# A change to a kernel

A Trainium2 kernel in raw Bass. Each change is traced through the code before it is run; then its result is given, and at the end why.

## The inputs

From the reference program:

~~~python
kernel_name = 'mk_flamingo_gated_d2_seqx_r8_d25e2c'
~~~

The reference program's inputs, by name, type and shape:

~~~text
x: float32 [8, 128, 256]
ctx_2048: float32 [8, 128, 256]
g_xattn: float32 [2]
g_ffn: float32 [2]
L0_xattn_ssm_kernel: float32 [16, 256]
L0_xattn_D: float32 [16]
L0_ffn_w_gate: float32 [256, 64]
L0_ffn_w_shared_up: float32 [256, 128]
L0_ffn_w_shared_down: float32 [64, 256]
L0_ffn_w_up: float32 [64, 256, 64]
L0_ffn_w_down: float32 [64, 32, 256]
L1_xattn_time_decay: float32 [256]
L1_xattn_time_first: float32 [256]
L1_ffn_gate_weight: float32 [8, 256]
L1_ffn_w_gate: float32 [8, 176, 256]
L1_ffn_w_up: float32 [8, 176, 256]
L1_ffn_w_down: float32 [8, 256, 176]
L1_ffn_w_shared_gate: float32 [352, 256]
L1_ffn_w_shared_up: float32 [352, 256]
L1_ffn_w_shared_down: float32 [256, 352]
~~~

## The kernel

This version passes the check below. Parts that the changes do not touch are left out, as marked.

~~~python
from contextlib import ExitStack
import concourse.bass as bass
from concourse import mybir
F32 = mybir.dt.float32
F32R = mybir.dt.float32r
BF16 = mybir.dt.bfloat16
U32 = mybir.dt.uint32
I32 = mybir.dt.int32
ALU = mybir.AluOpType
ACT = mybir.ActivationFunctionType
AX = mybir.AxisListType
P = 128
B, R, C = 8, 128, 256
NT = C // P
HEADS, HD = 16, 8
HG = 4
NHG = HEADS // HG
KW = HD * HD
BLK = NT * HG
LN_EPS = 1e-5
KT = 3
CP = KT * P
# ... lines 23 to 32 left out
WD1 = [ES1 * min(CF1, H1 - a) for a in range(0, H1, CF1)]
CH1 = len(WD1)
UW1 = 2 * sum(WD1)
NK1 = sum(-(-w // P) for w in WD1)
Q1 = CH0 * B
L0 = 4
W0 = NT * UW0 + NK0 * C
NP0 = 16
PC0 = W0 // NP0
NPZ, NPL = 1, 5
GR1 = 4
NU1 = GR1 * B
PCU1 = NT * UW1 // NU1
ND1 = NK1
DPR = 3 * KT
D1_OVER = -(-DPR * C // (2 * CP))
DP0 = ND1 - KT - 1
DOWNS0 = [list(range(a, b)) for a, b in ((0, 0), (0, 0), (0, 2), (2, 4), (4, 7), (7, DP0))]
Z0_POOL = (0, 1, 2, 3)
LAG = 3
Q_END = Q1 + CH1 * B
DOWNS1 = [list(range(DP0 + a, DP0 + b)) for a, b in ((0, 2), (2, 2), (2, 3), (3, ND1 - DP0), (0, 0))]
PIECES0 = (1, 2, 4, 5)
SPLITS0 = (0, 1, 3, 4)
RT0, RT1 = 11, 11
WK = 10
PK = 2
Y0 = 4
S_GATE, S_TD, S_FS = 0, 4, 4 + NT
S_WG0 = S_FS + NT
S_WG1 = S_WG0 + NT * E0
SMALL = S_WG1 + NT * E1
def build(nc, small_d, x, ctx_t, ctx_rev, conv_pad, w0, w1, taps_d, out):
    es = ExitStack()
    with es:
        def sb(name, shape, dt=F32, stack=es):
            return stack.enter_context(nc.sbuf_tensor(name, shape, dt))
        def pb(name, shape):
            return es.enter_context(nc.psum_tensor(name, shape, F32))
        def sem(name):
            return es.enter_context(nc.semaphore(name))
        small = sb("small", [P, SMALL])
        gates_sb = small[:, S_GATE:S_GATE + 4]
        td = small[:, S_TD:S_TD + NT]
        fs = small[:, S_FS:S_FS + NT]
        wg0 = small[:, S_WG0:S_WG1].rearrange("p (t e) -> p t e", t=NT)
        wg1 = small[:, S_WG1:SMALL].rearrange("p (t e) -> p t e", t=NT)
# ... lines 80 to 85 left out
        ident = sb("ident", [P, P])
        tri = sb("tri", [P, P], BF16)
        ones = sb("ones", [P, P], BF16)
        iota0 = sb("iota0", [P, E0])
        nhalf = sb("nhalf", [P, B])
        gt = sb("gt", [P, 4])
        tdc = sb("tdc", [P, NT])
        etd = sb("etd", [P, NT])
        dc = sb("dc", [P, NT])
        umax = sb("umax", [P, NT])
        umin = sb("umin", [P, NT])
        c1 = sb("c1", [P, NT])
        c2 = sb("c2", [P, NT])
        bst = sb("bst", [P, 6])
        mv = sb("mv", [P, 2])
        ve = sb("ve", [P, 1])
        rs = sb("rs", [P, 1])
        xn = sb("xn", [P, C])
        a_stage = ExitStack()
        padded = sb("padded", [HEADS, 3 * P + 1], stack=a_stage)
        bstq = sb("bstq", [P, B, 6], stack=a_stage)
        mvq = sb("mvq", [P, B, 2], stack=a_stage)
# ... lines 108 to 122 left out
        w1u_lo = sb("w1u_lo", [P, NT * UW1], F32R)
        ct = sb("ct", [P, NT, B, R])
        sil = sb("sil", [P, CP])
        av = sb("av", [P, CP])
        hw = sb("hw", [P, 2, CP])
        hT_hi = sb("hT_hi", [P, 2, CP], F32R)
        hT_lo = sb("hT_lo", [P, 2, CP], F32R)
        ek = sb("ek", [P, NT, R])
        ev = sb("ev", [P, NT, R])
        sa = sb("sa", [P, NT, R + 1])
        sb_ = sb("sb_", [P, NT, R + 1])
        xn2 = sb("xn2", [P, C])
        yt = xn2[:, :].rearrange("p (t r) -> p t r", t=NT)
        eq = sb("eq", [P, TOP0, E0])
        xT = sb("xT", [P, NT, R])
        xT_hi = sb("xT_hi", [P, 2, NT, R], F32R)
        xT_lo = sb("xT_lo", [P, 2, NT, R], F32R)
        es0 = sb("es0", [P, E0])
        sc = sb("sc", [P, E0])
# ... lines 142 to 156 left out
        U = [pb(f"U{i}", [P, 2, 512]) for i in range(2)]
        HT = [pb(f"HT{i}", [P, 512]) for i in range(2)]
        DN = pb("DN", [P, 512])
        M0 = pb("M0", [P, 512])
        Y = [U[0][:, 0, :], U[0][:, 1, :], U[1][:, 0, :], U[1][:, 1, :]]
        M = [M0, HT[0], HT[1], DN] + Y
        TURN, LG, PS = M0[:, 0:C], M0[:, C:C + E0], M0[:, C + E0:C + 2 * E0]
        g1 = g[:, :, E0 - E1:E0 - E1 + ES1]
        LG1 = M0[:, C:C + E1]
        def up0(low, t, a, b):
            return (w0_hi, w0_lo)[low][:, t * UW0 + a:t * UW0 + b]
        def up1(low, t, a, b):
            return (w1u_hi, w1u_lo)[low][:, t * UW1 + a:t * UW1 + b]
        def down0(low, k):
            return (w0_hi, w0_lo)[low][:, NT * UW0 + k * C:NT * UW0 + (k + 1) * C]
        def down1_at(k):
            return (k // DPR) * UW0 + (k % DPR) * C
        def down1(low, k):
            return (w0_hi, w0_lo)[low][:, down1_at(k):down1_at(k) + C]
        ctx_in = [sem(f"ctx_in{i}") for i in range(NT)]
        x_in, small_in, ct_in, out_done = sem("x_in"), sem("small_in"), sem("ct_in"), sem("out_done")
        toep0_in, toep_in = sem("toep0_in"), sem("toep_in")
        w0_in = [sem(f"w0_in{i}") for i in range(L0)]
        w1_in = [sem(f"w1_in{i}") for i in range(L0)]
        down1_in = [sem(f"down1_in{j}") for j in range(CH1)]
        pad_in, with_d, taps_out = sem("pad_in"), sem("with_d"), sem("taps_out")
        memset_ok, const_ok, iota_ok = sem("memset_ok"), sem("const_ok"), sem("iota_ok")
        passed_dve, passed_pool = sem("passed_dve"), sem("passed_pool")
        setup_dve, setup_act = sem("setup_dve"), sem("setup_act")
        s0_hi, s0_lo = sem("s0_hi"), sem("s0_lo")
        s1_hi, s1_lo = sem("s1_hi"), sem("s1_lo")
        qstep, qvar_ok, qrstd_ok, qn_ok = sem("qstep"), sem("qvar_ok"), sem("qrstd_ok"), sem("qn_ok")
        qT_ps, qT_ok = sem("qT_ps"), sem("qT_ok")
        z_dve, z_pool, z0_pool = sem("z_dve"), sem("z_pool"), sem("z0_pool")
        conv_ps, oc_ok = sem("conv_ps"), sem("oc_ok")
        prod_ok = sem("prod_ok")
        oT_ps, x1_ok = sem("oT_ps"), sem("x1_ok")
        ln_step, var_ok, rstd_ok, xn_ok = sem("ln_step"), sem("var_ok"), sem("rstd_ok"), sem("xn_ok")
        xT_ps, xT_ok, xT_hi_ok, xT_lo_ok = sem("xT_ps"), sem("xT_ok"), sem("xT_hi_ok"), sem("xT_lo_ok")
        lg_ps, nmx_ok, exp_ok, route, mask_ok = sem("lg_ps"), sem("nmx_ok"), sem("exp_ok"), sem("route"), sem("mask_ok")
        pos_ps, g_ok, run_ok = sem("pos_ps"), sem("g_ok"), sem("run_ok")
        up_ps, sil_ok, av_ok, hw_ok = sem("up_ps"), sem("sil_ok"), sem("av_ok"), sem("hw_ok")
        hT_ps, hT_hi_ok, hT_lo_ok, down_ps = sem("hT_ps"), sem("hT_hi_ok"), sem("hT_lo_ok"), sem("down_ps")
        x2_ok, x4_ok, pad_ok, hpad_ok = sem("x2_ok"), sem("x4_ok"), sem("pad_ok"), sem("hpad_ok")
        ln2_step, var2_ok, rstd2_ok, xn2_ok = sem("ln2_step"), sem("var2_ok"), sem("rstd2_ok"), sem("xn2_ok")
        kT_ps, ek_ok, ev_ok, wk, pk = sem("kT_ps"), sem("ek_ok"), sem("ev_ok"), sem("wk"), sem("pk")
        y_ok, yT_ps, x3_ok = sem("y_ok"), sem("yT_ps"), sem("x3_ok")
        block = es.enter_context(nc.Block())
        def tiles(width):
            return -(-width // P)
        def width0(j, last=False):
            return WD0[j] if j < CH0 else (WD1 if last else WD0)[j - CH0]
        def width1(j):
            return WD1[j % CH1]
        def pieces0(columns):
            return -(-columns // PC0)
        def z_dve_count(hg, h):
            own = [i for i in range(HG) if i not in Z0_POOL]
            return HG + len(own) * (hg - 1) + own.index(h) + 1 if hg else h + 1
        def dyn(t, b):
            if isinstance(b, int):
                return t[:, b]
            return t[:, bass.ds(b, 1)].rearrange("p o c -> p (o c)")
        def ctx_of(b):
            if isinstance(b, int):
                return ct[:, :, b, :]
            return ct[:, :, bass.ds(b, 1), :].rearrange("p t o r -> p t (o r)")
        @block.sync
        def _(sp):
            def toeplitz(hg, signal):
                src = bass.AP(taps_d.tensor, hg * (HG * 3 * P), [[1, P], [3 * P, HG], [1, 2 * P]])
                sp.dma_start(tz[:, hg % 2], src).then_inc(signal, 16)
# ... lines 229 to 261 left out
        def _(pool):
# ... lines 263 to 273 left out
            def z_of(t, hg, h, signal):
                rows = cr[:, t, :, bass.ds(hg * (HG * HD) + h * HD, HD)]
                pool.tensor_tensor(z[:, t, h, :].rearrange("p (b i j) -> p b i j", b=B, i=HD),
                                   rows.unsqueeze(3).to_broadcast([P, B, HD, HD]),
                                   rows.unsqueeze(2).to_broadcast([P, B, HD, HD]), ALU.mult).then_inc(signal, 1)
            def low0(m):
                pool.wait_ge(s0_hi, m + 1)
                at = bass.ds(m * PC0, PC0)
                pool.tensor_tensor(w0_lo[:, at], w0_raw[:, at], w0_hi[:, at].bitcast(F32),
                                   ALU.subtract).then_inc(s0_lo, 1)
# ... lines 284 to 290 left out
            with pool.Fori(0, NHG - 1) as hg:
                for h in range(HG):
                    pool.wait_ge(conv_ps, BLK * hg + NT * (h + 1))
                    z_of(1, hg + 1, h, z_pool)
                    if h in Z0_POOL:
                        z_of(0, hg + 1, h, z0_pool)
                    if h < NPZ:
                        low0(NPZ * hg + h)
            for m in range(NPZ * (NHG - 1), NP0 - NPL):
                low0(m)
            def rstd(n):
                pool.wait_ge(var_ok, n + 1)
                pool.tensor_tensor(rs[:], ve[:], nhalf[:, 0:1], ALU.pow).then_inc(rstd_ok, 1)
            def rstd2(b):
                pool.wait_ge(var2_ok, b + 1)
                pool.tensor_tensor(rs2[:], ve2[:], nhalf[:, 0:1], ALU.pow).then_inc(rstd2_ok, 1)
            def xT_low(n, par):
                pool.wait_ge(xT_hi_ok, n + 1)
                pool.tensor_tensor(xT_lo[:, par], xT[:], xT_hi[:, par].bitcast(F32), ALU.subtract)\
                    .then_inc(xT_lo_ok, 1)
            def weigh(q, par, weights, experts, width):
                pool.wait_ge(av_ok, q + 1)
                if not (isinstance(q, int) and q < 2):
                    pool.wait_ge(hT_ps, q - 1)
                pool.tensor_tensor(hw[:, par, 0:width].rearrange("p (e h) -> p e h", e=experts),
                                   av[:, 0:width].rearrange("p (e h) -> p e h", e=experts),
                                   weights.unsqueeze(2).to_broadcast([P, experts, width // experts]), ALU.mult)\
                    .then_inc(hw_ok, 1)
            def weigh0(q, c, par):
                experts = WD0[c] // H0
                weigh(q, c % 2, g[:, par, c * CE0:c * CE0 + experts], experts, WD0[c])
            def weigh1(q, c, par):
                weigh(q, (CH1 * par + c) % 2, g1[:, par, :], ES1, WD1[c])
            def low_up1(m):
                pool.wait_ge(s1_hi, m + 1)
                at = bass.ds(m * PCU1, PCU1)
                pool.tensor_tensor(w1u_lo[:, at], w1_raw[:, at], w1u_hi[:, at].bitcast(F32),
                                   ALU.subtract).then_inc(s1_lo, 1)
            def own_terms(b):
                pool.wait_ge(ct_in, 16)
                pool.wait_ge(ek_ok, b + 1)
                pool.tensor_tensor(ev[:], ek[:], ctx_of(b), ALU.mult).then_inc(ev_ok, 1)
            def scaled_sum(b, s, count):
                pool.wait_ge(wk, WK * b + count)
                pool.tensor_tensor(s[:, :, 0:R], s[:, :, 0:R], c1[:].unsqueeze(2).to_broadcast([P, NT, R]),
                                   ALU.mult).then_inc(pk, 1)
            def divided(b):
                pool.wait_ge(kT_ps, b + 1)
                pool.sem_inc(passed_pool, 1)
                pool.tensor_copy(yt[:, :, 0:1], ctx_of(b)[:, :, 0:1]).then_inc(y_ok, 1)
                pool.wait_ge(wk, WK * b + WK)
                pool.tensor_tensor(yt[:, :, 1:R], ev[:, :, 1:R], ek[:, :, 1:R], ALU.mult).then_inc(y_ok, 1)
            def low_down1(k):
                pool.wait_ge(s1_hi, NU1 + k + 1)
                at = down1_at(k)
                pool.tensor_tensor(w0_lo[:, at:at + C], w0_raw[:, at:at + C], w0_hi[:, at:at + C].bitcast(F32),
                                   ALU.subtract).then_inc(s1_lo, 1)
            def step0(b, par, first, last):
                q = CH0 * b + LAG
                for k in range(CH0):
                    c, tile_par = (k + LAG) % CH0, par if k < CH0 - LAG else 1 - par
                    if k == 0:
                        if not first:
                            rstd2(b - 1)
                        rstd(b + 1)
                    if k == 1:
                        xT_low(b + 1, 1 - par)
                    if k == 3 and not first:
                        scaled_sum(b - 1, sb_, 2)
                    if k == CH0 - LAG:
                        pool.wait_ge(g_ok, b + 2)
                    if k == 5 and not first:
                        divided(b - 1)
                    (weigh1 if last and c < LAG else weigh0)(q + k, c, tile_par)
                    if k == 2 and not first:
                        own_terms(b - 1)
                    if k == 3 and not first:
                        scaled_sum(b - 1, sa, 4)
                    if last:
                        for m in DOWNS0[k]:
                            low_down1(m)
                    elif first and k > 1:
                        for m in (2 * k - 4, 2 * k - 3):
                            low_up1(m)
                    elif not first and k in PIECES0:
                        low_up1(GR1 * b + (GR1 + PIECES0.index(k)))
            rstd(0)
            low0(NP0 - NPL)
            xT_low(0, 0)
            for m in range(NP0 - NPL + 1, NP0):
                low0(m)
            pool.wait_ge(g_ok, 1)
            for c in range(LAG):
                weigh0(c, c, 0)
            step0(0, 0, True, False)
            with pool.Fori(0, (B - 2) // 2) as i:
                for k in range(2):
                    step0(2 * i + (k + 1), 1 - k, False, False)
            step0(B - 1, 1, False, True)
            def step1(b, par, first, last):
                q = CH1 * b + (Q1 + LAG)
                for k in range(CH1 if not last else CH1 - LAG):
                    if k == 0:
                        if first:
                            rstd2(B - 1)
                        if not last:
                            rstd(b + (B + 1))
                    if k == 1 and not last:
                        xT_low(b + (B + 1), 1 - par)
                    if k == 2 and first:
                        scaled_sum(B - 1, sb_, 2)
                        scaled_sum(B - 1, sa, 4)
                    if k == CH1 - LAG:
                        pool.wait_ge(g_ok, b + (B + 2))
                    if k == 4 and first:
                        divided(B - 1)
                    weigh1(q + k, (k + LAG) % CH1, par if k < CH1 - LAG else 1 - par)
                    if k == 1 and first:
                        own_terms(B - 1)
                    if first:
                        for m in DOWNS1[k]:
                            low_down1(m)
            step1(0, 0, True, False)
            with pool.Fori(0, (B - 2) // 2) as i:
                for k in range(2):
                    step1(2 * i + (k + 1), 1 - k, False, False)
            step1(B - 1, 1, False, True)
        @block.scalar
        def _(act):
            act.wait_ge(small_in, 16)
            act.activation(gt[:], gates_sb, ACT.Tanh).then_inc(setup_act, 1)
            act.wait_ge(setup_dve, 4)
            act.activation(etd[:], tdc[:], ACT.Exp).then_inc(setup_act, 1)
            act.wait_ge(setup_act, 2)
            act.activation(dc[:], etd[:], ACT.Exp, scale=-1.0).then_inc(setup_act, 1)
            act.activation(c1[:], umax[:], ACT.Exp, scale=-1.0).then_inc(setup_act, 1)
            act.activation(c2[:], umin[:], ACT.Exp).then_inc(setup_act, 1)
            for b in range(B):
                act.wait_ge(qT_ps, b + 1)
                act.activation(qt[:, :, b, :], M[b % 4][:, 0:C].rearrange("p (t r) -> p t r", t=NT),
                               ACT.Copy).then_inc(qT_ok, 1)
            for i in range(L0):
                act.wait_ge(w0_in[i], 16)
                for m in range(i * NP0 // L0, (i + 1) * NP0 // L0):
                    at = slice(m * PC0, (m + 1) * PC0)
                    act.activation(w0_hi[:, at], w0_raw[:, at], ACT.Copy).then_inc(s0_hi, 1)
            def turned(n, par):
                act.wait_ge(xT_ps, n + 1)
                act.activation(xT[:].rearrange("p t r -> p (t r)"), TURN, ACT.Copy).then_inc(xT_ok, 1)
                act.activation(xT_hi[:, par].rearrange("p t r -> p (t r)"), TURN, ACT.Copy).then_inc(xT_hi_ok, 1)
            def exp0(b):
                act.wait_ge(lg_ps, b + 1)
                act.activation(es0[:], LG, ACT.Exp, scale=-1.0).then_inc(exp_ok, 1)
            def exp1(b):
                act.wait_ge(nmx_ok, b + 1)
                act.activation(es0[:, 0:E1], LG1, ACT.Exp, bias=nmx[:, 0:1]).then_inc(exp_ok, 1)
            def ek_of(b):
                act.wait_ge(kT_ps, b + 1)
                act.activation(ek[:].rearrange("p t r -> p (t r)"), TURN, ACT.Exp).then_inc(ek_ok, 1)
            def silu(q, par, width):
                act.wait_ge(up_ps, q + 1)
                if not (isinstance(q, int) and q == 0):
                    act.wait_ge(av_ok, q)
                act.activation(sil[:, 0:width], U[par][:, 0, 0:width], ACT.Silu).then_inc(sil_ok, 1)
            def high(q, par, width):
                act.wait_ge(hT_ps, q + 1)
                if not (isinstance(q, int) and q < 2):
                    act.wait_ge(down_ps, q - 1)
                n = tiles(width) * P
                act.activation(hT_hi[:, par, 0:n], HT[par][:, 0:n], ACT.Copy).then_inc(hT_hi_ok, 1)
            def split_up1(m):
                at = bass.ds(m * PCU1, PCU1)
                act.activation(w1u_hi[:, at], w1_raw[:, at], ACT.Copy).then_inc(s1_hi, 1)
            def split_down1(k):
                if k % KT == 0:
                    act.wait_ge(down1_in[k // KT], 16)
                at = down1_at(k)
                act.activation(w0_hi[:, at:at + C], w0_raw[:, at:at + C], ACT.Copy).then_inc(s1_hi, 1)
            def step0(b, par, first, last):
                q = CH0 * b + LAG
                for k in range(CH0):
                    silu(q + k, (k + LAG) % 2, width0(k + LAG, last))
                    if k == 1:
                        turned(b + 1, 1 - par)
                    high(q + (k - 2), (k + LAG) % 2, width0(k + 1, last))
                    if last:
                        for m in DOWNS0[k]:
                            split_down1(m)
                    elif first and k > 1:
                        if k == 2:
                            act.wait_ge(w1_in[0], 16)
                        for m in (2 * k - 4, 2 * k - 3):
                            split_up1(m)
                    elif not first and k in SPLITS0:
                        split_up1(GR1 * b + (GR1 + SPLITS0.index(k)))
                    if k == 1:
                        if last:
                            exp1(0)
                        else:
                            exp0(b + 1)
                        if not first:
                            ek_of(b - 1)
# ... lines 493 to 529 left out
        def _(pe):
            def turn(dst, src):
                return pe.transpose(dst, src, ident[:])
            pe.wait_ge(const_ok, 4)
            def q_turn(b):
                pe.wait_ge(qn_ok, b + 1)
                if b >= 4:
                    pe.wait_ge(qT_ok, b - 3)
                for t in range(NT):
                    mm = turn(M[b % 4][:, t * P:(t + 1) * P], qn[:, b, t * P:(t + 1) * P])
                mm.then_inc(qT_ps, 1)
# ... lines 541 to 575 left out
            def pre(n):
                pe.wait_ge(xn_ok, n + 1)
                for t in range(NT):
                    mm = turn(TURN[:, t * P:(t + 1) * P], xn[:, t * P:(t + 1) * P])
                mm.then_inc(xT_ps, 1)
            def logits(n, w, dst):
                pe.wait_ge(xT_hi_ok, n + 1)
                if not (isinstance(n, int) and n == 0):
                    pe.wait_ge(exp_ok, n)
                for t in range(NT):
                    mm = pe.matmul(dst, xT[:, t, :], w[:, t, :], start=(t == 0), stop=(t == NT - 1))
                mm.then_inc(lg_ps, 1)
            def places(b):
                pe.wait_ge(mask_ok, b + 1)
                pe.wait_ge(run_ok, b + 1)
                pe.matmul(PS, tri[:], maskb[:], start=True, stop=False)
                pe.matmul(PS, ones[:], run[:], start=False, stop=True).then_inc(pos_ps, 1)
# ... lines 593 to 611 left out
            def turn_h(q, par, width):
                pe.wait_ge(hw_ok, q + 1)
                if not (isinstance(q, int) and q < 2):
                    pe.wait_ge(hT_lo_ok, q - 1)
                for k in range(tiles(width)):
                    mm = turn(HT[par][:, k * P:(k + 1) * P], hw[:, par, k * P:(k + 1) * P])
                mm.then_inc(hT_ps, 1)
            def down(q, par, c, widths, w, free=None):
                n, chunks = tiles(widths[c]), len(widths)
                if isinstance(q, int) and q < CH0:
# ... lines 622 to 632 left out
            def kT(b):
                pe.wait_ge(xn2_ok, b + 1)
                pe.wait_ge(xT_hi_ok, b + 3)
                for t in range(NT):
                    mm = turn(TURN[:, t * P:(t + 1) * P], xn2[:, t * P:(t + 1) * P])
                mm.then_inc(kT_ps, 1)
            def yT(b):
                pe.wait_ge(y_ok, 2 * b + 2)
                for t in range(NT):
                    mm = turn(TURN[:, t * P:(t + 1) * P], yt[:, t, :])
                mm.then_inc(yT_ps, 1)
            def step0(b, par, first, last):
                q = CH0 * b + LAG
                for k in range(CH0):
                    c = (k + LAG) % CH0
                    if k < CH0 - LAG:
                        up(q + k, b, par, c, c % 2, up0, WD0)
                    elif last:
                        if c == 0:
                            pe.wait_ge(s1_lo, NU1)
                        up(q + k, b + 1, 1 - par, c, c % 2, up1, WD1)
                    else:
                        up(q + k, b + 1, 1 - par, c, c % 2, up0, WD0)
                    turn_h(q + (k - 2), c % 2, width0(k + 1, last))
                    if k == 1:
                        pre(b + 1)
                    down(q + (k - LAG), (c + 1) % 2, k, WD0, down0, (x2_ok, b) if k == 0 and not first else None)
                    if k == 1:
                        if not first:
                            kT(b - 1)
                        logits(b + 1, wg1 if last else wg0, LG1 if last else LG)
                    if k == CH0 - LAG and not last:
                        places(b + 1)
                if not first:
                    yT(b - 1)
# ... lines 668 to 679 left out
            def step1(b, par, first, last):
                q = CH1 * b + (Q1 + LAG)
                for k in range(CH1 if not last else CH1 - LAG):
# ... lines 683 to 690 left out
                    down(q + (k - LAG), 1 - upar, k, WD1, down1,
                         None if k else (x2_ok, B) if first else (x4_ok, b))
                    if k == 1:
                        if first:
# ... lines 695 to 710 left out
        def _(dve):
            def after(ins, s, value):
                ins.then_inc(s, 1)
                dve.wait_ge(s, value)
                dve.sem_inc(passed_dve, 1)
            dve.wait_ge(pad_in, 16)
            dve.tensor_tensor(padded[:, P - 1:P], padded[:, P - 1:P], padded[:, 3 * P:3 * P + 1], ALU.add)\
                .then_inc(with_d, 1)
            dve.wait_ge(iota_ok, 1)
            dve.tensor_copy(iota0[:], iota_i[:]).then_inc(setup_dve, 1)
            dve.sem_inc(prod_ok, Y0)
            def z_of(hg, h):
                rows = cr[:, 0, :, bass.ds(hg * (HG * HD) + h * HD, HD)]
                dve.tensor_tensor(z[:, 0, h, :].rearrange("p (b i j) -> p b i j", b=B, i=HD),
                                  rows.unsqueeze(3).to_broadcast([P, B, HD, HD]),
                                  rows.unsqueeze(2).to_broadcast([P, B, HD, HD]), ALU.mult).then_inc(z_dve, 1)
            dve.wait_ge(ctx_in[0], 16)
            for h in range(HG):
                z_of(0, h)
            dve.wait_ge(x_in, 16)
            for b in range(B):
                dve.bn_stats(bstq[:, b, :], xs[:, b, :]).then_inc(qstep, 1)
            dve.wait_ge(qstep, B)
            for b in range(B):
                dve.bn_aggr(mvq[:, b, :], bstq[:, b, :]).then_inc(qstep, 1)
            dve.wait_ge(qstep, 2 * B)
            dve.tensor_scalar(veq[:], mvq[:, :, 1], LN_EPS, None, ALU.add).then_inc(qvar_ok, 1)
            dve.wait_ge(small_in, 16)
            dve.tensor_scalar(umax[:], fs, 0.0, None, ALU.max).then_inc(setup_dve, 1)
            dve.tensor_scalar(umin[:], fs, 0.0, None, ALU.min).then_inc(setup_dve, 1)
            dve.tensor_scalar(tdc[:], td, 80.0, None, ALU.min).then_inc(setup_dve, 1)
            dve.wait_ge(qrstd_ok, 1)
            for b in range(B):
                dve.tensor_scalar(qn[:, b, :], xs[:, b, :], mvq[:, b, 0:1], rsq[:, b:b + 1],
                                  ALU.subtract, ALU.mult).then_inc(qn_ok, 1)
            dve.wait_ge(qT_ok, B)
            def sum_rows(hg, k):
                h, t = k // NT, k % NT
                dve.wait_ge(prod_ok, BLK * hg + (k + 1 + Y0))
                dve.tensor_reduce(oc[:, t, :, bass.ds(hg * (HG * HD) + h * HD, HD)],
                                  prod[:, k % 4, :].rearrange("p (b i j) -> p b j i", b=B, i=HD),
                                  AX.X, ALU.add).then_inc(oc_ok, 1)
            def step(hg, last):
                for k in range(BLK):
# ... lines 755 to 759 left out
                    dve.tensor_tensor(prod[:, k % 4, :].rearrange("p (b i j) -> p b i j", b=B, i=HD),
                                      Y[k % Y0].rearrange("p (b i j) -> p b i j", b=B, i=HD),
                                      q.unsqueeze(3).to_broadcast([P, B, HD, HD]), ALU.mult)\
                        .then_inc(prod_ok, 1)
                    if t == NT - 1 and not last and h not in Z0_POOL:
# ... lines 765 to 772 left out
            def tile_of(b):
                return dyn(xs, b)
            def stats(n, b, ready, count):
                dve.wait_ge(ready, count)
                dve.sem_inc(passed_dve, 1)
                after(dve.bn_stats(bst[:], tile_of(b)), ln_step, 2 * n + 1)
                after(dve.bn_aggr(mv[:], bst[:]), ln_step, 2 * n + 2)
                dve.tensor_scalar(ve[:], mv[:, 1:2], LN_EPS, None, ALU.add).then_inc(var_ok, 1)
            def normed(n, b):
                if not (isinstance(n, int) and n == 0):
                    dve.wait_ge(xT_ps, n)
                dve.wait_ge(rstd_ok, n + 1)
                dve.tensor_scalar(xn[:], tile_of(b), mv[:, 0:1], rs[:, 0:1], ALU.subtract, ALU.mult)\
                    .then_inc(xn_ok, 1)
            def add_conv(b):
                dve.wait_ge(oT_ps, b + 1)
                dve.scalar_tensor_tensor(out=xs[:, b, :], in0=M[b][:, 0:C], scalar=gt[:, 0:1],
                                         in1=xs[:, b, :], op0=ALU.mult, op1=ALU.add).then_inc(x1_ok, 1)
            dve.wait_ge(setup_act, 5)
            add_conv(0)
            stats(0, 0, x1_ok, 1)
            add_conv(1)
            add_conv(2)
            normed(0, 0)
            for b in range(3, B):
                add_conv(b)
            dve.memset(run[:], 0.0).then_inc(run_ok, 1)
            dve.memset(sa[:, :, 0:1], 0.0).then_inc(pad_ok, 1)
            dve.memset(sb_[:, :, 0:1], 1.0).then_inc(pad_ok, 1)
            dve.memset(g[:, :, E0:ES0], 1.0).then_inc(pad_ok, 1)
            dve.wait_ge(pad_ok, 3)
            def best(top, experts, at):
                after(dve.max(v8[:], sc[:, 0:experts]), route, at + 1)
                after(dve.max_index(i8[:], v8[:], sc[:, 0:experts]), route, at + 2)
                after(dve.tensor_copy(f8[:], i8[:]), route, at + 3)
                dve.tensor_tensor(eq[:, 0:top, 0:experts],
                                  iota0[:, 0:experts].unsqueeze(1).to_broadcast([P, top, experts]),
                                  f8[:, 0:top].unsqueeze(2).to_broadcast([P, top, experts]),
                                  ALU.is_equal).then_inc(route, 1)
            def chosen(top, experts, at):
                dve.wait_ge(route, at + 4)
                after(dve.tensor_reduce(mask[:, 0:experts], eq[:, 0:top, 0:experts].rearrange("p k e -> p e k"),
                                        AX.X, ALU.add), route, at + 5)
            def route0(b):
                at = RT0 * b
                dve.wait_ge(exp_ok, b + 1)
                after(dve.tensor_scalar(sc[:], es0[:], 1.0, None, ALU.add), route, at + 1)
                after(dve.reciprocal(sc[:], sc[:]), route, at + 2)
                best(TOP0, E0, at + 2)
            def chosen0(b):
                chosen(TOP0, E0, RT0 * b + 2)
                dve.tensor_copy(maskb[:], mask[:]).then_inc(mask_ok, 1)
            def scores0(b):
                at = RT0 * b + 7
                dve.tensor_tensor(msc[:], mask[:], sc[:], ALU.mult).then_inc(route, 1)
                dve.tensor_reduce(den[:], v8[:, 0:TOP0], AX.X, ALU.add).then_inc(route, 1)
                dve.wait_ge(route, at + 2)
                dve.reciprocal(rden[:], den[:]).then_inc(route, 1)
            def weights0(b, par):
                at = RT0 * b + 10
                dve.wait_ge(pos_ps, b + 1)
                if not (isinstance(b, int) and b == 0):
                    dve.wait_ge(hw_ok, CH0 * b - CH0 + 1)
                dve.wait_ge(route, at)
                after(dve.scalar_tensor_tensor(out=g[:, par, 0:E0], in0=PS, scalar=float(CAP0), in1=msc[:],
                                               op0=ALU.is_lt, op1=ALU.mult), route, at + 1)
                dve.tensor_scalar(g[:, par, 0:E0], g[:, par, 0:E0], rden[:, 0:1], None, ALU.mult).then_inc(g_ok, 1)
                dve.tensor_tensor(run[:], run[:], maskb[:], ALU.add).then_inc(run_ok, 1)
            def logit_max(b):
                dve.wait_ge(lg_ps, b + (B + 1))
                dve.tensor_reduce(nmx[:], LG1, AX.X, ALU.max, negate=True).then_inc(nmx_ok, 1)
            def route1(b):
                at = RT1 * b + RT0 * B
                dve.wait_ge(exp_ok, b + (B + 1))
                after(dve.tensor_reduce(den[:], es0[:, 0:E1], AX.X, ALU.add), route, at + 1)
                after(dve.reciprocal(rden[:], den[:]), route, at + 2)
                after(dve.tensor_scalar(sc[:, 0:E1], es0[:, 0:E1], rden[:, 0:1], None, ALU.mult), route, at + 3)
                best(TOP1, E1, at + 3)
            def weights1(b, par):
                at = RT1 * b + RT0 * B
                chosen(TOP1, E1, at + 3)
                dve.tensor_tensor(msc[:, 0:E1], mask[:, 0:E1], sc[:, 0:E1], ALU.mult).then_inc(route, 1)
                dve.tensor_reduce(den[:], v8[:, 0:TOP1], AX.X, ALU.add).then_inc(route, 1)
                dve.wait_ge(route, at + 10)
                after(dve.reciprocal(rden[:], den[:]), route, at + 11)
                dve.tensor_scalar(g1[:, par, 0:E1], msc[:, 0:E1], rden[:, 0:1], None, ALU.mult).then_inc(g_ok, 1)
            def act_of(q, par, width):
                dve.wait_ge(sil_ok, q + 1)
                if not (isinstance(q, int) and q == 0):
                    dve.wait_ge(hw_ok, q)
                dve.tensor_tensor(av[:, 0:width], sil[:, 0:width], U[par][:, 1, 0:width], ALU.mult).then_inc(av_ok, 1)
            def low(q, par, width):
                dve.wait_ge(hT_hi_ok, q + 1)
                n = tiles(width) * P
                dve.tensor_tensor(hT_lo[:, par, 0:n], HT[par][:, 0:n], hT_hi[:, par, 0:n].bitcast(F32),
                                  ALU.subtract).then_inc(hT_lo_ok, 1)
            def add(q, b, gate, done):
                dve.wait_ge(down_ps, q)
                dve.scalar_tensor_tensor(out=tile_of(b), in0=DN[:, 0:C], scalar=gt[:, gate:gate + 1],
                                         in1=tile_of(b), op0=ALU.mult, op1=ALU.add).then_inc(done, 1)
            def stats2(b):
                dve.wait_ge(x2_ok, b + 1)
                dve.sem_inc(passed_dve, 1)
                after(dve.bn_stats(bst2[:], tile_of(b)), ln2_step, 2 * b + 1)
            def variance2(b):
                after(dve.bn_aggr(mv2[:], bst2[:]), ln2_step, 2 * b + 2)
                dve.tensor_scalar(ve2[:], mv2[:, 1:2], LN_EPS, None, ALU.add).then_inc(var2_ok, 1)
            def normed2(b):
                dve.wait_ge(rstd2_ok, b + 1)
                dve.tensor_scalar(xn2[:], tile_of(b), mv2[:, 0:1], rs2[:, 0:1], ALU.subtract, ALU.mult)\
                    .then_inc(xn2_ok, 1)
            def scan(b, dst, src, ready):
                dve.wait_ge(*ready)
                for t in range(NT):
                    dve.tensor_tensor_scan(dst[:, t, 1:R + 1], dc[:, t:t + 1].to_broadcast([P, R]),
                                           src[:, t, :], 0.0, ALU.mult, ALU.add).then_inc(wk, 1)
            def with_own(b, own, s, count):
                dve.wait_ge(pk, PK * b + count)
                for t in range(NT):
                    dve.scalar_tensor_tensor(out=own[:, t, :], in0=own[:, t, :], scalar=c2[:, t:t + 1],
                                             in1=s[:, t, 0:R], op0=ALU.mult, op1=ALU.add).then_inc(wk, 1)
            def inverse(b, t):
                dve.wait_ge(wk, WK * b + 6)
                dve.reciprocal(ek[:, t, :], ek[:, t, :]).then_inc(wk, 1)
            def add_y(b):
                dve.wait_ge(yT_ps, b + 1)
                dve.scalar_tensor_tensor(out=tile_of(b), in0=TURN, scalar=gt[:, 1:2],
                                         in1=tile_of(b), op0=ALU.mult, op1=ALU.add).then_inc(x3_ok, 1)
            def step0(b, par, first, last):
                q = CH0 * b + LAG
                def act(k):
                    act_of(q + k, (k + LAG) % 2, width0(k + LAG, last))
                def low_of(k):
                    low(q + (k - 2), (k + LAG) % 2, width0(k + 1, last))
                if not first:
                    stats2(b - 1)
                    variance2(b - 1)
                if last:
                    stats(B, 0, x3_ok, 1)
                else:
                    stats(b + 1, b + 1, x1_ok, B)
                act(0)
                if not first:
                    normed2(b - 1)
                normed(b + 1, 0 if last else b + 1)
                low_of(0)
                act(1)
                low_of(1)
                if last:
                    logit_max(0)
                    route1(0)
                else:
                    route0(b + 1)
                act(2)
                low_of(2)
                if last:
                    weights1(0, 1 - par)
                else:
                    chosen0(b + 1)
                if not first:
                    scan(b - 1, sb_, ek, (ek_ok, b))
                if not last:
                    scores0(b + 1)
                act(3)
                if not first:
                    scan(b - 1, sa, ev, (ev_ok, b))
                low_of(3)
                if not first:
                    with_own(b - 1, ek, sb_, 1)
                if not first:
                    inverse(b - 1, 0)
                if not last:
                    weights0(b + 1, 1 - par)
                act(4)
                low_of(4)
                if not first:
                    inverse(b - 1, 1)
                    with_own(b - 1, ev, sa, 2)
                act(5)
                low_of(5)
                add(q + LAG, b, 2, x2_ok)
                if not first:
                    add_y(b - 1)
            route0(0)
            chosen0(0)
            scores0(0)
            weights0(0, 0)
# ... lines 960 to 967 left out
            def step1(b, par, first, last):
                q = CH1 * b + (Q1 + LAG)
                last_b = B - 1
                def act(k):
                    act_of(q + k, (CH1 * par + LAG + k) % 2, width1(k + LAG))
                def low_of(k):
                    low(q + (k - 2), (CH1 * par + LAG + k) % 2, width1(k + 1))
                if first:
                    stats2(last_b)
                    variance2(last_b)
                if not last:
                    stats(b + (B + 1), b + 1, x3_ok, b + 2)
                act(0)
                if first:
                    normed2(last_b)
                if not last:
                    normed(b + (B + 1), b + 1)
                low_of(0)
                act(1)
                low_of(1)
                if last:
                    low_of(2)
                    low_of(3)
                    add(Q_END, b, 3, x4_ok)
                    return
                logit_max(b + 1)
                if first:
                    scan(last_b, sb_, ek, (ek_ok, B))
                route1(b + 1)
                if first:
                    scan(last_b, sa, ev, (ev_ok, B))
                low_of(2)
                weights1(b + 1, 1 - par)
                act(2)
                if first:
                    with_own(last_b, ek, sb_, 1)
                    inverse(last_b, 0)
                act(3)
                low_of(3)
                if first:
                    inverse(last_b, 1)
                    with_own(last_b, ev, sa, 2)
                act(4)
                low_of(4)
                add(q + 2, b, 3, x4_ok)
                if first:
                    add_y(last_b)
            step1(0, 0, True, False)
            with dve.Fori(0, (B - 2) // 2) as i:
                for k in range(2):
                    step1(2 * i + (k + 1), 1 - k, False, False)
            step1(B - 1, 1, False, True)
_SHAPE = (B, R, C)
def kernel(x, ctx_2048, g_xattn, g_ffn, L0_xattn_ssm_kernel, L0_xattn_D, L0_ffn_w_gate, L0_ffn_w_shared_up,
# ... lines 1022 to 1028 left out
    def channels_first(a):
        return a.reshape(NT, P, -1).transpose(1, 0, 2).reshape(P, -1)
    def rows_first(a):
        return a.reshape(-1, P, C).transpose(1, 0, 2).reshape(P, -1)
# ... lines 1033 to 1039 left out
    def gate_value(gate, value, widths):
        ends = np.cumsum(widths)
        return channels_first(np.concatenate([w[:, e - n:e] for e, n in zip(ends, widths) for w in (gate, value)],
                                             axis=1))
    def padded_rows(w):
        return rows_first(np.concatenate([w, np.zeros((-len(w) % P, C), f32)]))
# ... lines 1046 to 1051 left out
    def by_chunk(experts, shared):
        w = np.concatenate([experts, shared]).reshape(ES1, H1, C)
        return [w[:, a:a + CF1].reshape(-1, C) for a in range(0, H1, CF1)]
# ... lines 1055 to 1058 left out
    def on_all(a):
        return np.broadcast_to(np.asarray(a).reshape(1, -1), (P, np.size(a)))
# ... lines 1061 to 1068 left out
    args = [nc.dram_tensor(k, v.shape, F32, kind="ExternalInput").ap() for k, v in arrays.items()]
    args.append(nc.dram_tensor("taps_with_d", (HEADS, 3 * P), F32, kind="Internal").ap())
    args.append(nc.dram_tensor("out_x", _SHAPE, F32, kind="ExternalOutput").ap())
# ... lines 1072 to 1075 left out
~~~

## The check

Each version is built for the chip and then run in the instruction-level simulator with its race detector on. The run must end, and the outputs must be finite and agree with the reference within bounds. A version can fail by a data race, a semaphore race, a deadlock, NaN or inf, wrong values, a read of memory that it has not written, or a refusal by the build. The simulator fills memory that was never written with NaN and refuses most reads of bytes that still belong to an earlier tile.

## Change 1, to the kernel above

~~~diff
--- before.py
+++ after.py
@@ -39,7 +39,7 @@
 W0 = NT * UW0 + NK0 * C
 NP0 = 16
 PC0 = W0 // NP0
-NPZ, NPL = 1, 5
+NPZ, NPL = 1, 6
 GR1 = 4
 NU1 = GR1 * B
 PCU1 = NT * UW1 // NU1
@@ -55,8 +55,7 @@
 PIECES0 = (1, 2, 4, 5)
 SPLITS0 = (0, 1, 3, 4)
 RT0, RT1 = 11, 11
-WK = 10
-PK = 2
+EK, EV, WK = 4, 2, 8
 Y0 = 4
 S_GATE, S_TD, S_FS = 0, 4, 4 + NT
 S_WG0 = S_FS + NT
@@ -92,10 +91,8 @@
         tdc = sb("tdc", [P, NT])
         etd = sb("etd", [P, NT])
         dc = sb("dc", [P, NT])
-        umax = sb("umax", [P, NT])
+        nmax = sb("nmax", [P, NT])
         umin = sb("umin", [P, NT])
-        c1 = sb("c1", [P, NT])
-        c2 = sb("c2", [P, NT])
         bst = sb("bst", [P, 6])
         mv = sb("mv", [P, 2])
         ve = sb("ve", [P, 1])
@@ -129,6 +126,8 @@
         hT_lo = sb("hT_lo", [P, 2, CP], F32R)
         ek = sb("ek", [P, NT, R])
         ev = sb("ev", [P, NT, R])
+        own_k = sb("own_k", [P, NT, R])
+        own_v = sb("own_v", [P, NT, R])
         sa = sb("sa", [P, NT, R + 1])
         sb_ = sb("sb_", [P, NT, R + 1])
         xn2 = sb("xn2", [P, C])
@@ -326,20 +325,17 @@
                 at = bass.ds(m * PCU1, PCU1)
                 pool.tensor_tensor(w1u_lo[:, at], w1_raw[:, at], w1u_hi[:, at].bitcast(F32),
                                    ALU.subtract).then_inc(s1_lo, 1)
-            def own_terms(b):
+            def with_values(b):
                 pool.wait_ge(ct_in, 16)
-                pool.wait_ge(ek_ok, b + 1)
+                pool.wait_ge(ek_ok, EK * b + EK)
                 pool.tensor_tensor(ev[:], ek[:], ctx_of(b), ALU.mult).then_inc(ev_ok, 1)
-            def scaled_sum(b, s, count):
-                pool.wait_ge(wk, WK * b + count)
-                pool.tensor_tensor(s[:, :, 0:R], s[:, :, 0:R], c1[:].unsqueeze(2).to_broadcast([P, NT, R]),
-                                   ALU.mult).then_inc(pk, 1)
+                pool.tensor_tensor(own_v[:], own_k[:], ctx_of(b), ALU.mult).then_inc(ev_ok, 1)
             def divided(b):
                 pool.wait_ge(kT_ps, b + 1)
                 pool.sem_inc(passed_pool, 1)
                 pool.tensor_copy(yt[:, :, 0:1], ctx_of(b)[:, :, 0:1]).then_inc(y_ok, 1)
                 pool.wait_ge(wk, WK * b + WK)
-                pool.tensor_tensor(yt[:, :, 1:R], ev[:, :, 1:R], ek[:, :, 1:R], ALU.mult).then_inc(y_ok, 1)
+                pool.tensor_tensor(yt[:, :, 1:R], own_v[:, :, 1:R], own_k[:, :, 1:R], ALU.mult).then_inc(y_ok, 1)
             def low_down1(k):
                 pool.wait_ge(s1_hi, NU1 + k + 1)
                 at = down1_at(k)
@@ -355,17 +351,13 @@
                         rstd(b + 1)
                     if k == 1:
                         xT_low(b + 1, 1 - par)
-                    if k == 3 and not first:
-                        scaled_sum(b - 1, sb_, 2)
                     if k == CH0 - LAG:
                         pool.wait_ge(g_ok, b + 2)
                     if k == 5 and not first:
                         divided(b - 1)
                     (weigh1 if last and c < LAG else weigh0)(q + k, c, tile_par)
                     if k == 2 and not first:
-                        own_terms(b - 1)
-                    if k == 3 and not first:
-                        scaled_sum(b - 1, sa, 4)
+                        with_values(b - 1)
                     if last:
                         for m in DOWNS0[k]:
                             low_down1(m)
@@ -377,11 +369,12 @@
             rstd(0)
             low0(NP0 - NPL)
             xT_low(0, 0)
-            for m in range(NP0 - NPL + 1, NP0):
-                low0(m)
+            low0(NP0 - NPL + 1)
+            low0(NP0 - NPL + 2)
             pool.wait_ge(g_ok, 1)
             for c in range(LAG):
                 weigh0(c, c, 0)
+                low0(NP0 - LAG + c)
             step0(0, 0, True, False)
             with pool.Fori(0, (B - 2) // 2) as i:
                 for k in range(2):
@@ -397,16 +390,13 @@
                             rstd(b + (B + 1))
                     if k == 1 and not last:
                         xT_low(b + (B + 1), 1 - par)
-                    if k == 2 and first:
-                        scaled_sum(B - 1, sb_, 2)
-                        scaled_sum(B - 1, sa, 4)
                     if k == CH1 - LAG:
                         pool.wait_ge(g_ok, b + (B + 2))
                     if k == 4 and first:
                         divided(B - 1)
                     weigh1(q + k, (k + LAG) % CH1, par if k < CH1 - LAG else 1 - par)
                     if k == 1 and first:
-                        own_terms(B - 1)
+                        with_values(B - 1)
                     if first:
                         for m in DOWNS1[k]:
                             low_down1(m)
@@ -423,8 +413,6 @@
             act.activation(etd[:], tdc[:], ACT.Exp).then_inc(setup_act, 1)
             act.wait_ge(setup_act, 2)
             act.activation(dc[:], etd[:], ACT.Exp, scale=-1.0).then_inc(setup_act, 1)
-            act.activation(c1[:], umax[:], ACT.Exp, scale=-1.0).then_inc(setup_act, 1)
-            act.activation(c2[:], umin[:], ACT.Exp).then_inc(setup_act, 1)
             for b in range(B):
                 act.wait_ge(qT_ps, b + 1)
                 act.activation(qt[:, :, b, :], M[b % 4][:, 0:C].rearrange("p (t r) -> p t r", t=NT),
@@ -446,7 +434,11 @@
                 act.activation(es0[:, 0:E1], LG1, ACT.Exp, bias=nmx[:, 0:1]).then_inc(exp_ok, 1)
             def ek_of(b):
                 act.wait_ge(kT_ps, b + 1)
-                act.activation(ek[:].rearrange("p t r -> p (t r)"), TURN, ACT.Exp).then_inc(ek_ok, 1)
+                act.wait_ge(setup_dve, 4)
+                for dst, bias in ((ek, nmax), (own_k, umin)):
+                    for t in range(NT):
+                        act.activation(dst[:, t, :], TURN[:, t * R:(t + 1) * R], ACT.Exp, bias=bias[:, t:t + 1])\
+                            .then_inc(ek_ok, 1)
             def silu(q, par, width):
                 act.wait_ge(up_ps, q + 1)
                 if not (isinstance(q, int) and q == 0):
@@ -736,7 +728,7 @@
             dve.wait_ge(qstep, 2 * B)
             dve.tensor_scalar(veq[:], mvq[:, :, 1], LN_EPS, None, ALU.add).then_inc(qvar_ok, 1)
             dve.wait_ge(small_in, 16)
-            dve.tensor_scalar(umax[:], fs, 0.0, None, ALU.max).then_inc(setup_dve, 1)
+            dve.tensor_scalar(nmax[:], fs, 0.0, -1.0, ALU.max, ALU.mult).then_inc(setup_dve, 1)
             dve.tensor_scalar(umin[:], fs, 0.0, None, ALU.min).then_inc(setup_dve, 1)
             dve.tensor_scalar(tdc[:], td, 80.0, None, ALU.min).then_inc(setup_dve, 1)
             dve.wait_ge(qrstd_ok, 1)
@@ -788,7 +780,7 @@
                 dve.wait_ge(oT_ps, b + 1)
                 dve.scalar_tensor_tensor(out=xs[:, b, :], in0=M[b][:, 0:C], scalar=gt[:, 0:1],
                                          in1=xs[:, b, :], op0=ALU.mult, op1=ALU.add).then_inc(x1_ok, 1)
-            dve.wait_ge(setup_act, 5)
+            dve.wait_ge(setup_act, 3)
             add_conv(0)
             stats(0, 0, x1_ok, 1)
             add_conv(1)
@@ -887,13 +879,13 @@
                     dve.tensor_tensor_scan(dst[:, t, 1:R + 1], dc[:, t:t + 1].to_broadcast([P, R]),
                                            src[:, t, :], 0.0, ALU.mult, ALU.add).then_inc(wk, 1)
             def with_own(b, own, s, count):
-                dve.wait_ge(pk, PK * b + count)
-                for t in range(NT):
-                    dve.scalar_tensor_tensor(out=own[:, t, :], in0=own[:, t, :], scalar=c2[:, t:t + 1],
-                                             in1=s[:, t, 0:R], op0=ALU.mult, op1=ALU.add).then_inc(wk, 1)
+                dve.wait_ge(wk, WK * b + count)
+                if own is own_v:
+                    dve.wait_ge(ev_ok, EV * b + EV)
+                dve.tensor_tensor(own[:], own[:], s[:, :, 0:R], ALU.add).then_inc(wk, 1)
             def inverse(b, t):
-                dve.wait_ge(wk, WK * b + 6)
-                dve.reciprocal(ek[:, t, :], ek[:, t, :]).then_inc(wk, 1)
+                dve.wait_ge(wk, WK * b + 3)
+                dve.reciprocal(own_k[:, t, :], own_k[:, t, :]).then_inc(wk, 1)
             def add_y(b):
                 dve.wait_ge(yT_ps, b + 1)
                 dve.scalar_tensor_tensor(out=tile_of(b), in0=TURN, scalar=gt[:, 1:2],
@@ -930,24 +922,24 @@
                 else:
                     chosen0(b + 1)
                 if not first:
-                    scan(b - 1, sb_, ek, (ek_ok, b))
+                    scan(b - 1, sb_, ek, (ek_ok, b * EK))
+                    with_own(b - 1, own_k, sb_, 2)
                 if not last:
                     scores0(b + 1)
                 act(3)
                 if not first:
-                    scan(b - 1, sa, ev, (ev_ok, b))
+                    inverse(b - 1, 0)
                 low_of(3)
                 if not first:
-                    with_own(b - 1, ek, sb_, 1)
-                if not first:
-                    inverse(b - 1, 0)
+                    scan(b - 1, sa, ev, (ev_ok, b * EV))
                 if not last:
                     weights0(b + 1, 1 - par)
                 act(4)
+                if not first:
+                    with_own(b - 1, own_v, sa, 6)
                 low_of(4)
                 if not first:
                     inverse(b - 1, 1)
-                    with_own(b - 1, ev, sa, 2)
                 act(5)
                 low_of(5)
                 add(q + LAG, b, 2, x2_ok)
@@ -992,21 +984,21 @@
                     return
                 logit_max(b + 1)
                 if first:
-                    scan(last_b, sb_, ek, (ek_ok, B))
+                    scan(last_b, sb_, ek, (ek_ok, B * EK))
                 route1(b + 1)
                 if first:
-                    scan(last_b, sa, ev, (ev_ok, B))
+                    with_own(last_b, own_k, sb_, 2)
                 low_of(2)
                 weights1(b + 1, 1 - par)
                 act(2)
                 if first:
-                    with_own(last_b, ek, sb_, 1)
                     inverse(last_b, 0)
+                    scan(last_b, sa, ev, (ev_ok, B * EV))
+                    with_own(last_b, own_v, sa, 6)
                 act(3)
                 low_of(3)
                 if first:
                     inverse(last_b, 1)
-                    with_own(last_b, ev, sa, 2)
                 act(4)
                 low_of(4)
                 add(q + 2, b, 3, x4_ok)
~~~

### Trace

1. The hunks in order.
- `NPL` 5 to 6: split of `low0` calls on Pool, semaphore `s0_lo`.
- `WK`, `PK` become `EK, EV, WK = 4, 2, 8`: targets on `ek_ok`, `ev_ok`, `wk`; `pk` goes unused.
- `umax`, `c1`, `c2` go; `nmax` [P, NT] comes; `own_k`, `own_v` [P, NT, R] are added.
- Pool: `own_terms` becomes `with_values` (two products); `scaled_sum` goes; `divided` reads `own_v`, `own_k`.
- Pool `step0`/`step1`: the `scaled_sum` calls go.
- Pool prologue: the last three `low0` calls interleave with `weigh0`.
- ACT: `c1`, `c2` activations go; `ek_of` writes `ek` and `own_k` in four activations with a bias.
- DVE: `nmax` made; `setup_act` target 5 to 3; `with_own`, `inverse` rewritten; order in `step0`, `step1` changed.

2. `NPL`. Is every piece still done once, in order? The hg loop (0..2, `NPZ` 1) does 0, 1, 2; `range(3, 10)` does 3..9; then `low0(10)`, `low0(11)`, `low0(12)`, and `low0(13 + c)` for c = 0, 1, 2. That makes 16 pieces with ascending `m`, so `s0_lo` still reaches 16.

3. Can the interleaving deadlock? `weigh0(0)` needs `av_ok` 1, hence up(0), and 13 pieces are already issued by then. Up columns come first in `w0`: `NT * UW0` is four times the sum of `WD0`, while the down part is about twice it (`NK0 * C`). So up ends near two thirds, about piece 11 of 16. The exact waits in `up` are left out. `weigh0(2)` adds only `hT_ps` >= 1, and that needs `hw_ok`, already supplied. The printed lines give no cycle.

4. Setup counts. `setup_dve` gets `iota0`, `nmax`, `umin`, `tdc` = 4, so `act.wait_ge(setup_dve, 4)` covers both bias tiles. `setup_act` gets `gt`, `etd`, `dc` = 3, matching DVE's `wait_ge(setup_act, 3)`. `tensor_scalar(nmax, fs, 0.0, -1.0, max, mult)` is a two-op immediate form, SBUF to SBUF. The bias column is a [128,1] per-partition operand, which the Trainium skill's ScalarE page allows. `own_k` and `own_v` add 2 KiB per partition; the total cannot be formed from the printed lines.

5. Algebra. Old: `own*c2 + c1*s`, with s the scan of exp(k). The scan is linear, so scanning exp(k - max(fs,0)) gives `c1*s`; exp(k + min(fs,0)) gives `own*c2`. Column 0 of `sb_` is 1.0 and no longer scaled, but `yt[:, :, 0:1]` is copied from ctx, so only a nonzero divisor is wanted there. Values agree if the ordering holds.

6. `wk` per batch in `step0`: scan `sb_` gives 2; `with_own(own_k, 2)` waits 2 and gives 3; `inverse 0` waits 3 and gives 4; scan `sa` gives 6; `with_own(own_v, 6)` waits 6 and gives 7; `inverse 1` waits 3 and gives 8. `divided` waits 8b+8. For b-1 = 0 the final value is 8; for 3 it is 32; for the last batch, 7, `step1` has the same order and ends at 64. All increments are DVE's. Counts close.

7. `ek_ok`: four per batch; `scan(b - 1, sb_, ek, (ek_ok, b * EK))` waits 4, 8, ..., and Pool waits `EK*b + EK`. `ev_ok`: two per batch, `b * EV` and `EV*b + EV` agree.

8. Does ACT overwrite `ek` or `own_k` of the earlier batch too soon? `ek_of(b)` waits `kT_ps` b+1. PE issues `kT(b)` after `yT(b-1)`, which waits `y_ok` 2b, set by `divided(b-1)` after `wk` 8b. That in turn follows every `with_own`, `scan` and `inverse` of batch b-1, and `with_own(own_v)` waited for both Pool products. The reuse across batches is ordered.

9. TURN's bank M0. Four reads by ACT now follow `kT`; does `places(b + 1)` write PS in that bank under them? `places` waits `mask_ok` b+2, which DVE gives in `chosen0` after `act(2)`. `act(2)` waits `sil_ok` of the silu at k = 2, behind `ek_of` on ACT's strict FIFO. `logits` precedes `exp0`, which precedes `ek_of`. Closed for `step0`; `step1` is partly left out.

10. New reads within one batch. Who touches `own_k` after ACT writes it?
- Pool: `pool.wait_ge(ek_ok, EK * b + EK)`, then `ev` from `ek`, then `pool.tensor_tensor(own_v[:], own_k[:], ctx_of(b), ALU.mult)`, a read of `own_k`.
- DVE: `with_own(b - 1, own_k, sb_, 2)`, an in-place write `dve.tensor_tensor(own[:], own[:], s[:, :, 0:R], ALU.add)`.
The product must use `own_k` before the sum is added. Does anything make DVE wait for the Pool read?

11. `with_own` waits `wk` 8b+2, which is DVE's own count. The `ev_ok` wait is under `if own is own_v`, so it is skipped for `own_k`. The scan before it waits `ek_ok`, an ACT semaphore. The first DVE wait on `ev_ok` is the `sa` scan, after both `with_own(own_k)` and `inverse(b-1, 0)`, two writers of `own_k`.

12. Could `hw_ok` order it indirectly? First trip with work: `step0(1, ...)`, q = CH0 + LAG. `act(2)` is `act_of(q + 2)` and waits `hw_ok` q+2, so Pool has finished weigh(q+1). Pool runs `with_values(0)` after weigh(q+2), which itself needs `av_ok` q+3 from that very `act(2)`. A count proving `with_values` done would be that of weigh(q+3), needed by `act(4)`, which DVE issues after `with_own(own_k)`. `chosen0` waits only `route`. No edge exists from the Pool read to the DVE write.

13. The opposite order? Pool waits only `ek_ok`, not `wk`, so no edge runs from DVE to Pool either. The old code had DVE wait `pk`, given by `scaled_sum` at k = 3, after `own_terms` at k = 2; that wait went with the removed block. The Trainium skill's overview says engines run in parallel and unsynchronised access to the same memory is a hazard.

14. `step1(first)`: Pool runs `with_values(B - 1)` at k = 1 after weigh1(q+1); DVE runs `with_own(last_b, own_k, sb_, 2)` before `act(2)`, again without `ev_ok`. The same pair is unordered there.

15. Other new accesses: `with_own(own_v)` waits `ev_ok`; `divided` waits `wk` 8b+8; `sa` and `sb_` stay on DVE with `wk` waits. These are ordered.

16. Forecast: the unordered pair on `own_k`, Pool read against DVE write, exists on every schedule from the first call of batch 0 in `step0(1)`. If DVE wins, `own_v` also takes the wrong factor, but the race is met first. No earlier build fault or deadlock is shown by the printed lines.

Verdict before the run: it fails with a data race (chance of passing: 4 in 100).

### Result

The version failed with a data race.

~~~text
RaceCondition: Single-core race (core 0)
WRITE(own_k) without proper synchronization with prior op READ(own_k) which is Pool instruction #87, but this WRITE is only synchronized with Pool instructions through #83.
Prior Instruction I-360 :  PL TensorTensor out=[dt.float32@own_v_set:[[256, 128], [1, 256]]] in=[dt.float32@own_k_set:[[256, 128], [1, 256]], dt.float32@ct_set:R[Pool_tmp_358][[2048, 128], [1024, 2], [1, 128]]] op=AluOpType.mult  update:S[ev_ok]++1
Current Instruction I-3504 : DVE TensorTensor wait:S[wk]>=R[DVE_tmp_3501] out=[dt.float32@own_k_set:[[256, 128], [1, 256]]] in=[dt.float32@own_k_set:[[256, 128], [1, 256]], dt.float32@sb__set:[[258, 128], [129, 2], [1, 128]]] op=AluOpType.add  update:S[wk]++1
~~~

## Trying a fix

Steps 10 to 14 found it: Pool's I-360, instruction #87, is the `own_v` product; DVE's I-3504, synchronized only through #83, is `with_own` on `own_k`. Making its `ev_ok` wait unconditional orders both call sites, `step0` and `step1`, after both Pool products.

~~~diff
--- before.py
+++ after.py
@@ -881,6 +881,5 @@
             def with_own(b, own, s, count):
                 dve.wait_ge(wk, WK * b + count)
-                if own is own_v:
-                    dve.wait_ge(ev_ok, EV * b + EV)
+                dve.wait_ge(ev_ok, EV * b + EV)
                 dve.tensor_tensor(own[:], own[:], s[:, :, 0:R], ALU.add).then_inc(wk, 1)
             def inverse(b, t):
~~~

Count `EV * b + EV` includes the `own_k` read, so the sum follows it. The new risk is deadlock: in `step0` the Pool products need `weigh` after `act(2)`, already issued; in `step1` they need only `act(1)`. Neither precedes a Pool wait on `g_ok` that DVE still owes. No count or allocation changes. Left-out PE and ACT lines, or a hidden second race, remain the doubt; a pass is likely. Chance of passing: 83 in 100.

The patched version passed the check.

The pass bears out the cure. `EV * b + EV` counts both Pool products of the batch, the second of which reads `own_k`, so no smaller count would cover that read. DVE work issued behind the wait is held back with the sum. No separate run tested the `step1` call, and the patched version was not run on a chip.

"they need only `act(1)`" is too narrow: `with_values` also waits `ct_in` and `ek_ok`. "Neither precedes a Pool wait on `g_ok`" is false: both precede one. Pool reaches that wait only after the products, so it cannot hold them back.

## Why change 1 failed

An in-place write has to be ordered after every read of the old value by another engine. Here nothing ordered the sum on `own_k` after the Pool product that reads it.

Before the change `ek` was guarded twice: by `wait_ge(pk, ...)`, and by `scan(b - 1, sa, ev, (ev_ok, b))`, which DVE issued before the sum. The change moved the in-place sum to `own_k`, dropped the first guard and issued the scan after the sum. A chip could form `own_v` from the sum or its reciprocal.

The trace in hindsight. The forecast before the run was right. Steps 10 to 13 decided it.

Step 13 has one false phrase and one omission. Pool does not wait "only `ek_ok`": `with_values` also has `pool.wait_ge(ct_in, 16)`, which gives no edge from the DVE sum. The old order also had the `ev_ok` wait of the `sa` scan ahead of the sum, besides `pk`. The step's conclusion holds.

The pair in step 14 was not reported by the failing run; the code shows it, and the patch orders it too. Steps 3 and 9 rested on left-out lines; the patched version ran to its end with those parts of the change in place.

To carry over. When a change lets one engine update a buffer in place whose old value another engine also reads, check that the update is ordered after that read, by a wait on the read's own semaphore or on one that can rise only after it, above all where the wait is conditional, or where the old one was removed or moved behind the update.
